# Rebalanced evacuation of turned probabilities over the last four graphs, and a split, pipelined tail for the final graph

A Trainium2 kernel in raw Bass, reviewed for correctness before it was run.

## The reference

~~~python
import numpy as np
import jax
import jax.numpy as jnp
def _softmax(x, axis=-1):
    return jax.nn.softmax(x, axis=axis)
def _gelu(x):
    return jax.nn.gelu(x, approximate=True)
def _silu(x):
    return jax.nn.silu(x)
def _sigmoid(x):
    return jax.nn.sigmoid(x)
def _layernorm(x, axis=-1, eps=1e-05):
    m = jnp.mean(x, axis=axis, keepdims=True)
    v = jnp.var(x, axis=axis, keepdims=True)
    return (x - m) / jnp.sqrt(v + eps)
def _scatter_add(tgt, idx, src, axis=0):
    return tgt.at[idx].add(src)
def _segment_sum(src, seg, n):
    return jax.ops.segment_sum(src, seg, n)
kernel_name = 'mk_adj_resnorm_d1_adj_r2_4fe635'
def setup_inputs(seed: int=0):
    np.random.seed(seed)
    _w = jnp.asarray
    def _rec_inputs():
        import jax
        import jax.numpy as jnp
        _gk = jax.random.key(seed)
        x = 7.22e-05 + 1 * jax.random.normal(jax.random.fold_in(_gk, 1), (32, 256, 256), jnp.float32)
        _a = jax.random.bernoulli(jax.random.fold_in(_gk, 2), 0.0625, (32, 256, 256))
        _a = jnp.logical_or(_a, jnp.swapaxes(_a, -1, -2))
        _a = jnp.logical_or(_a, jnp.eye(256, dtype=bool))
        _af = _a.astype(jnp.float32)
        _af = _af * jax.random.uniform(jax.random.fold_in(_gk, 3), (32, 256, 256), jnp.float32, 0.05, 1)
        adj = _af
        return (x, adj)
    x, adj = _rec_inputs()
    def _L0_gnn_setup():
        import jax, jax.numpy as jnp
        import numpy as np
        EMBED_DIM = 256
        NUM_HEADS = 8
        HEAD_DIM = EMBED_DIM // NUM_HEADS
        SCALE = HEAD_DIM ** (-0.5)
        B, S = (16, 512)
        key = jax.random.key(seed)
        ks = jax.random.split(key, 12)
        init = lambda k, shape: jax.random.normal(k, shape, dtype=jnp.float32) * EMBED_DIM ** (-0.5)
        return {'x': jax.random.normal(ks[0], (B, S, EMBED_DIM), dtype=jnp.float32), 'adj_matrix': jax.random.uniform(ks[1], (B, S, S), dtype=jnp.float32), 'bond_matrix': jax.random.uniform(ks[2], (B, S, S), dtype=jnp.float32), 'Wq': init(ks[3], (EMBED_DIM, EMBED_DIM)), 'bq': jnp.zeros((EMBED_DIM,), jnp.float32), 'Wk': init(ks[4], (EMBED_DIM, EMBED_DIM)), 'bk': jnp.zeros((EMBED_DIM,), jnp.float32), 'Wv': init(ks[5], (EMBED_DIM, EMBED_DIM)), 'bv': jnp.zeros((EMBED_DIM,), jnp.float32), 'Wo': init(ks[6], (EMBED_DIM, EMBED_DIM)), 'bo': jnp.zeros((EMBED_DIM,), jnp.float32), 'seq_len': S}
    _L0_gnn_all = _L0_gnn_setup()
    _L0_gnn_in = {k: v for k, v in _L0_gnn_all.items() if k in ('Wq', 'bq', 'Wk', 'bk', 'Wv', 'bv', 'Wo', 'bo')}
    del _L0_gnn_all
    return {'x': x, 'adj': adj, 'L0_gnn_Wq': _L0_gnn_in['Wq'], 'L0_gnn_bq': _L0_gnn_in['bq'], 'L0_gnn_Wk': _L0_gnn_in['Wk'], 'L0_gnn_bk': _L0_gnn_in['bk'], 'L0_gnn_Wv': _L0_gnn_in['Wv'], 'L0_gnn_bv': _L0_gnn_in['bv'], 'L0_gnn_Wo': _L0_gnn_in['Wo'], 'L0_gnn_bo': _L0_gnn_in['bo']}
def reference(x, adj, L0_gnn_Wq, L0_gnn_bq, L0_gnn_Wk, L0_gnn_bk, L0_gnn_Wv, L0_gnn_bv, L0_gnn_Wo, L0_gnn_bo):
    import jax
    import jax.numpy as jnp
    def _L0_gnn_ref(x, adj_matrix, bond_matrix, Wq, bq, Wk, bk, Wv, bv, Wo, bo, seq_len):
        import jax, jax.numpy as jnp
        import numpy as np
        EMBED_DIM = 256
        NUM_HEADS = 8
        HEAD_DIM = EMBED_DIM // NUM_HEADS
        SCALE = HEAD_DIM ** (-0.5)
        B, S = (16, 512)
        b = x.shape[0]
        def proj(W, bias):
            y = jnp.einsum('bse,fe->bsf', x, W) + bias
            return y.reshape(b, seq_len, NUM_HEADS, HEAD_DIM).transpose(0, 2, 1, 3)
        q, k, v = (proj(Wq, bq), proj(Wk, bk), proj(Wv, bv))
        scores = jnp.einsum('bhqd,bhkd->bhqk', q, k) * SCALE
        mask = (adj_matrix + bond_matrix)[:, None, :, :]
        scores = scores * mask
        attn = jax.nn.softmax(scores, axis=-1)
        ctx = jnp.einsum('bhqk,bhkd->bhqd', attn, v)
        ctx = ctx.transpose(0, 2, 1, 3).reshape(b, seq_len, EMBED_DIM)
        return jnp.einsum('bse,fe->bsf', ctx, Wo) + bo
    x = _layernorm(x + _L0_gnn_ref(x, adj, adj, L0_gnn_Wq, L0_gnn_bq, L0_gnn_Wk, L0_gnn_bk, L0_gnn_Wv, L0_gnn_bv, L0_gnn_Wo, L0_gnn_bo, 256), axis=-1)
    return x
_drawn_inputs = setup_inputs
def setup_inputs(seed=0):
    import zlib
    import numpy as np
    out = dict(_drawn_inputs(seed))
    spreads = {'L0_gnn_bq': (0.0, 0.457),
     'L0_gnn_bk': (0.0, 0.57),
     'L0_gnn_bv': (0.0, 0.1),
     'L0_gnn_bo': (0.0, 0.1)}
    factors = {}
    for name, (base, spread) in spreads.items():
        noise = np.random.default_rng([zlib.crc32(name.encode()), seed]).standard_normal(out[name].shape)
        drawn = base * np.exp(spread * noise) if base else spread * noise
        out[name] = jnp.asarray(drawn.astype(out[name].dtype))
    for name, factor in factors.items():
        out[name] = (out[name] * factor).astype(out[name].dtype)
    return out
~~~

## The kernel before

This version passed the check below.

~~~python
from contextlib import ExitStack
import concourse.bass as bass
from concourse import mybir
from concourse.alu_op_type import AluOpType as ALU
ACT = mybir.ActivationFunctionType
AXIS = mybir.AxisListType
F32 = mybir.dt.float32
F32R = mybir.dt.float32r
P = 128
B, S, E = 32, 256, 256
H, D = 8, 32
T = S // P
J = P // D
PAIRS = B // 2
EPS = 1e-5
LOWEST = -3.4028234e38
FACTOR = 2.0 * float(D) ** -0.5
RING = 4
TURNED = 12
KQ_SLOTS = {(0, 5): (0, 0), (0, 6): (0, 1), (1, 0): (1, 0), (1, 3): (1, 1),
            (1, 5): (2, 0), (1, 6): (2, 1), (0, 0): (3, 0), (0, 3): (3, 1)}
KQ_CUT_SLOTS = {(0, 7): 0, (1, 4): 1, (1, 7): 2, (0, 4): 3}
X_SLOTS = {(0, 1): 0, (0, 2): 1}
ON_ACT = (0, 4)
TERMS = [(a, b, t) for a, b in ((0, 0), (0, 1), (1, 0)) for t in range(T)]
def build(nc, x, x_t, adj, adj_t, wq, wk, wv, wo, bq, bk, bv, bo, out):
    ctx = ExitStack()
    with ctx:
        def sb(name, shape, dt=F32):
            return ctx.enter_context(nc.sbuf_tensor(name, shape, dt))
        def bank(name):
            return ctx.enter_context(nc.psum_tensor(name, [P, 512], F32))
        def sem(name):
            return ctx.enter_context(nc.semaphore(name))
        xt = sb("xt", [P, T, 2 * S])
        xt_parts = sb("xt_parts", [P, 2, 2, T, 2 * S], F32R)
        xr = sb("xr", [P, 2, 2, T, E])
        adj_rows = sb("adj_rows", [P, 2, 2, T, S])
        w_parts = sb("w_parts", [P, 2, 4, T, E], F32R)
        b_q, b_k, b_v = (sb(f"b_{n}", [P, T]) for n in "qkv")
        b_o = sb("b_o", [1, E])
        bias = sb("bias", [P, E])
        whole = sb("whole", [P, 2, 512])
        parts = sb("parts", [P, 4, T * 512], F32R)
        stack = sb("stack", [P, 2, 2, J, T * 512], F32R)
        v = sb("v", [P, 2, 2, T, E])
        top = sb("top", [P, 2, H, T])
        low_top = sb("low_top", [P, 2, H, T])
        sums = sb("sums", [P, 2, T, H])
        shares = sb("shares", [P, T, H])
        probs = sb("probs", [P, RING, T * S])
        turned_probs = sb("turned_probs", [P, TURNED, T * S])
        wide = sb("wide", [P, T, H, D])
        inverse = sb("inverse", [P, 2 * S])
        context = sb("context", [P, 2 * S])
        ctx_parts = sb("ctx_parts", [P, 2, 2, 2, S], F32R)
        y = sb("y", [P, 2, T, E])
        stats = sb("stats", [P, T, 6])
        mean_var = sb("mean_var", [P, T, 2])
        scale = sb("scale", [P, 4, T])
        result = sb("result", [P, 2, T, E])
        ident = sb("ident", [P, P])
        ones = sb("ones", [1, P])
        w_whole = turned_probs[:, 8:12, :].rearrange("p w (t e) -> p w t e", t=T)
        row_bank = [bank(f"row_bank{n}") for n in range(2)]
        turn_bank = [bank(f"turn_bank{n}") for n in range(2)]
        ctx_bank = bank("ctx_bank")
        inv_bank = bank("inv_bank")
        proj_bank = bank("proj_bank")
        out_bank = bank("out_bank")
        weight_in = [sem(f"weight_in_{n}") for n in "kqvo"]
        biases_in = sem("biases_in")
        x_in, adj_in, stored = (
            [sem(f"{name}{n}") for n in range(2)] for name in ("x_in", "adj_in", "stored"))
        xt_first = [sem(f"xt_first{t}") for t in range(T)]
        xt_in, xt_high, xt_low = sem("xt_in"), sem("xt_high"), sem("xt_low")
        wk_high, wk_low = sem("wk_high"), sem("wk_low")
        w_high, w_cut = sem("w_high"), sem("w_cut")
        stacked = [[[sem(f"stacked{n}_{w}_{j}") for j in range(J)] for w in "kq"] for n in range(2)]
        cleared, ident_cleared, ident_ready = sem("cleared"), sem("ident_cleared"), sem("ident_ready")
        bias_made, bias_ready = sem("bias_made"), sem("bias_ready")
        kq_made, kq_out, kq_high, kq_low = sem("kq_made"), sem("kq_out"), sem("kq_high"), sem("kq_low")
        v_made, v_ready = sem("v_made"), sem("v_ready")
        rows_made, rows_used, top_ready = sem("rows_made"), sem("rows_used"), sem("top_ready")
        probs_ready, turned = sem("probs_ready"), sem("turned")
        moved_dve, moved_act = sem("moved_dve"), sem("moved_act")
        shares_ready, widened, inv_made = sem("shares_ready"), sem("widened"), sem("inv_made")
        ctx_made, inverted, ctx_ready = sem("ctx_made"), sem("inverted"), sem("ctx_ready")
        ctx_high, ctx_low = sem("ctx_high"), sem("ctx_low")
        out_made, y_ready, stats_ready, mean_ready = (
            sem("out_made"), sem("y_ready"), sem("stats_ready"), sem("mean_ready"))
        var_added, sd_inverted, scale_ready = sem("var_added"), sem("sd_inverted"), sem("scale_ready")
        x_ready, result_ready = sem("x_ready"), sem("result_ready")
        def flat(tile):
            return tile.rearrange("p a b c -> p (a b c)")
        out_d = out.rearrange("b (t p) e -> b p t e", p=P)
        def wait(eng, what, value):
            if value > 0:
                eng.wait_ge(what, value)
        def head(pair, which, o, b):
            j, t = o // T, o % T
            return stack[:, pair % 2, which, j, t * 512 + b * S:t * 512 + (b + 1) * S]
        def kq_bank(c):
            return (*row_bank, *turn_bank)[c]
        def wait_moved(eng, g, o):
            if o < 0:
                g, o = g - 1, o + H
            if o in ON_ACT:
                wait(eng, moved_act, len(ON_ACT) * g + ON_ACT.index(o) + 1)
            else:
                wait(eng, moved_dve, (H - len(ON_ACT)) * g + o + 1 - sum(n < o for n in ON_ACT))
        def run_steps(step):
            for g in range(B + 3):
                step(g)
        def is_graph(g):
            return 0 <= g < B
        def is_pair(g):
            return 0 <= g // 2 < PAIRS
        def kq_ahead(g, o):
            return 3 if g % 2 else 4 if o >= 5 else 2
        def parted(a, n):
            order = "p t (c d j) -> p (t c) j d" if n < 2 else "p t (c j d) -> p (t c) j d"
            return w_parts[:, a, n].rearrange(order, c=T, j=J)
        def whole_weights(n):
            return w_whole[:, n].rearrange("p t (c j d) -> p (t c) j d", c=T, j=J)
        def parted_k(a, t):
            return w_parts[:, a, 0, t].rearrange("p (c d j) -> p c j d", c=T, j=J)
        def whole_k(t):
            return w_whole[:, 0, t].rearrange("p (c j d) -> p c j d", c=T, j=J)
        def fill(eng, pair, which, j):
            for n in range(2):
                if which == 0:
                    if pair == 0:
                        eng.wait_ge((kq_high, kq_low)[n], 2)
                    source = parts[j::J, n:n + 1, :].to_broadcast([D, 2, T * 512])
                else:
                    source = parts[j::J, 2:4, :]
                eng.dma_start(stack[n::2, pair % 2, which, j, :].bitcast(F32),
                              source.bitcast(F32)).then_inc(stacked[pair % 2][which][j], 16)
        block = ctx.enter_context(nc.Block())
        @block.sync
        def _(sp):
            for t in range(T):
                sp.dma_start(xt[:, t, :], x_t[0][:, t * 2 * S:(t + 1) * 2 * S]).then_inc(xt_first[t], 16)
            sp.dma_start(w_whole[:, 1], wq).then_inc(weight_in[1], 16)
            for tile, bias_dram in ((b_k, bk), (b_q, bq)):
                sp.dma_start(tile[:], bias_dram.rearrange("(j d) t -> d j t", j=J)).then_inc(biases_in, 16)
            for n, dram in ((2, wv), (3, wo)):
                sp.dma_start(w_whole[:, n], dram).then_inc(weight_in[n], 16)
            for tile, dram in ((b_v, bv), (b_o, bo)):
                sp.dma_start(tile[:], dram).then_inc(biases_in, 16)
            def load_x_t(pair):
                sp.wait_ge(xt_low, 2 * pair)
                sp.dma_start(xt[:].rearrange("p t s -> p (t s)"), x_t[pair]).then_inc(xt_in, 16)
            def fill_stacks(pair):
                for which in range(2):
                    sp.wait_ge(kq_low, 4 * pair + 2 * which + 2)
                    for j in range(J):
                        if pair > 1:
                            sp.wait_ge(rows_made, 8 * (2 * pair - 3) + 2 * j + 2)
                        fill(sp, pair, which, j)
            def step(g):
                if g % 2 == 0:
                    return
                if is_pair(g + 5):
                    load_x_t((g + 5) // 2)
                if is_pair(g + 3):
                    fill_stacks((g + 3) // 2)
            load_x_t(1)
            for j in range(J):
                fill(sp, 0, 0, j)
            load_x_t(2)
            sp.wait_ge(kq_low, 4)
            for j in range(J // 2, J):
                fill(sp, 0, 1, j)
            fill_stacks(1)
            run_steps(step)
        @block.tensor
        def _(pe):
            def rows(n, o):
                if o % T == 0:
                    for which in range(2):
                        pe.wait_ge(stacked[(n // 2) % 2][which][o // T],
                                   (n // 4) * 32 + 32)
                wait(pe, rows_used, 8 * n + o - 1)
                if n == 0 and o == 0:
                    pe.wait_ge(kq_low, 4)
                q, key = head(n // 2, 1, o, n % 2), head(n // 2, 0, o, n % 2)
                for t in range(T):
                    last = nc.tensor.matmul(row_bank[o % 2][:, t * S:(t + 1) * S], q[:, t * P:(t + 1) * P], key,
                                            start=(t == 0), stop=True, skip_group_check=True)
                last.then_inc(rows_made, 1)
            def turn_probs(g, o):
                pe.wait_ge(probs_ready, 8 * g + o + 1)
                if g == 0 and o == 0:
                    pe.wait_ge(ident_ready, 1)
                wait_moved(pe, g, o - 2)
                for t in range(T):
                    for c in range(T):
                        last = nc.tensor.transpose(turn_bank[o % 2][:, c * S + t * P:c * S + (t + 1) * P],
                                                   probs[:, o % RING, t * S + c * P:t * S + (c + 1) * P], ident[:])
                last.then_inc(turned, 1)
            def project_first(which, order):
                for c, (b, a, t) in order:
                    if which == 0:
                        pe.wait_ge((xt_high, xt_low)[b], t + 1)
                        pe.wait_ge((wk_high, wk_low)[a], t + 1)
                    else:
                        pe.wait_ge((w_high, w_cut)[a], 1)
                    chunk = 2 * which + c
                    last = nc.tensor.matmul(kq_bank(chunk)[:], w_parts[:, a, which, t, c * P:(c + 1) * P],
                                            xt_parts[:, 0, b, t, :], start=((b, a, t) == TERMS[0]),
                                            stop=((b, a, t) == TERMS[-1]), skip_group_check=True)
                    if (b, a, t) == TERMS[-1]:
                        last.then_inc(kq_made, 1)
            def project_kq(pair, c, half_):
                if c == 0:
                    pe.wait_ge((xt_high, xt_low)[half_], 2 * pair + 2)
                if half_ == 0:
                    wait(pe, kq_out, 4 * (pair - 1) + c)
                features = slice((c % 2) * P, (c % 2 + 1) * P)
                terms = len(TERMS) // 2
                for n, (b, a, t) in enumerate(TERMS[half_ * terms:(half_ + 1) * terms]):
                    last = nc.tensor.matmul(proj_bank[:], w_parts[:, a, c // 2, t, features],
                                            xt_parts[:, pair % 2, b, t, :], start=(half_ == 0 and n == 0),
                                            stop=(half_ == 1 and n == terms - 1), skip_group_check=True)
                if half_ == 1:
                    last.then_inc(kq_made, 1)
            def project_v(n):
                if n == 0:
                    pe.wait_ge(w_high, 2)
                    pe.wait_ge(w_cut, 2)
                wait(pe, y_ready, n - 3)
                wait(pe, v_ready, n)
                for tile in range(T):
                    nodes = slice((n % 2) * S + tile * P, (n % 2) * S + (tile + 1) * P)
                    for i, (a, c, t) in enumerate(TERMS):
                        last = nc.tensor.matmul(out_bank[:, tile * E:(tile + 1) * E],
                                                xt_parts[:, (n // 2) % 2, a, t, nodes],
                                                w_parts[:, c, 2, t, :], start=(tile == 0 and i == 0),
                                                stop=(i == len(TERMS) - 1), skip_group_check=True)
                last.then_inc(v_made, 1)
            def turn_shares(g):
                pe.wait_ge(widened, g + 1)
                if g == 0:
                    pe.wait_ge(bias_ready, 1)
                wait(pe, inverted, g)
                for half_ in range(2):
                    for t in range(T):
                        last = nc.tensor.transpose(inv_bank[:, half_ * S + t * P:half_ * S + (t + 1) * P],
                                                   wide[:, t, J * half_:J * (half_ + 1), :].rearrange("p h d -> p (h d)"),
                                                   ident[:])
                last.then_inc(inv_made, 1)
            def weigh_v(g):
                pe.wait_ge(v_ready, g + 1)
                wait(pe, ctx_ready, g)
                for o in (H - 1, *ON_ACT):
                    wait_moved(pe, g, o)
                for half_ in range(2):
                    for t in range(T):
                        for o in range(J * half_, J * half_ + J):
                            c = D * (o % J)
                            last = nc.tensor.matmul(ctx_bank[c:c + D, half_ * S:(half_ + 1) * S],
                                                    v[:, (g // 2) % 2, g % 2, t, o * D:(o + 1) * D],
                                                    turned_probs[:, (H * g + o) % TURNED, t * S:(t + 1) * S], start=(t == 0),
                                                    stop=(t == T - 1), tile_position=(0, c), skip_group_check=True)
                last.then_inc(ctx_made, 1)
            def project_out(g):
                pe.wait_ge(ctx_low, g + 1)
                pe.wait_ge(v_ready, min(g + 4, B))
                wait(pe, y_ready, g)
                for n in range(T):
                    nodes = slice(n * P, (n + 1) * P)
                    for i, (a, b, f) in enumerate(TERMS):
                        last = nc.tensor.matmul(out_bank[:, n * E:(n + 1) * E], ctx_parts[:, g % 2, a, f, nodes],
                                                w_parts[:, b, 3, f, :], start=(n == 0 and i == 0),
                                                stop=(i == len(TERMS) - 1), skip_group_check=True)
                last.then_inc(out_made, 1)
            def make_bias():
                pe.wait_ge(cleared, 1)
                pe.wait_ge(biases_in, 4 * 16)
                pe.wait_ge(weight_in[3], 16)
                nc.tensor.matmul(inv_bank[:, 0:E], ones[0:1, :], b_o[:], start=True, stop=False)
                for f in range(T):
                    last = nc.tensor.matmul(inv_bank[:, 0:E], b_v[:, f:f + 1].to_broadcast([P, P]),
                                            w_whole[:, 3, f, :], start=False, stop=(f == T - 1))
                last.then_inc(bias_made, 1)
            project_first(0, [(c, term) for term in TERMS for c in range(T)])
            project_first(1, [(c, term) for c in range(T) for term in TERMS])
            project_v(0)
            make_bias()
            for half_ in range(2):
                project_kq(1, 0, half_)
            rows(0, 0)
            rows(0, 1)
            for half_ in range(2):
                project_kq(1, 1, half_)
            rows(0, 2)
            rows(0, 3)
            for half_ in range(2):
                project_kq(1, 2, half_)
            def step(g):
                for o in range(H):
                    if is_graph(g):
                        turn_probs(g, o)
                    if o < 4 and is_graph(g):
                        rows(g, o + 4)
                    if o >= 4 and is_graph(g + 1):
                        rows(g + 1, o - 4)
                    if (g % 2, o) in KQ_SLOTS:
                        ahead = kq_ahead(g, o)
                        if is_pair(g + ahead):
                            project_kq((g + ahead) // 2, *KQ_SLOTS[g % 2, o])
                    if o == 1 and g == 0:
                        project_v(1)
                    if o == 1 and is_graph(g - 1):
                        weigh_v(g - 1)
                    if o == 2 and is_graph(g - 1):
                        turn_shares(g - 1)
                    if o == 4 and is_graph(g + 2):
                        project_v(g + 2)
                    if o == 7 and is_graph(g - 1):
                        project_out(g - 1)
            run_steps(step)
        @block.vector
        def _(dve):
            def reduce_rows(n, o):
                if o == 0:
                    dve.wait_ge(adj_in[(n // 2) % 2], (n // 4) * 16 + 16)
                wait(dve, turned, 8 * n + o - RING + 1)
                dve.wait_ge(rows_made, 8 * n + o + 1)
                for t in range(T):
                    last = nc.vector.tensor_tensor_reduce(
                        probs[:, o % RING, t * S:(t + 1) * S], row_bank[o % 2][:, t * S:(t + 1) * S],
                        adj_rows[:, (n // 2) % 2, n % 2, t, :], FACTOR, LOWEST, ALU.mult, ALU.max,
                        top[:, n % 2, o, t:t + 1])
                last.then_inc(rows_used, 1)
            def lower_top(n, o):
                dve.wait_ge(rows_used, 8 * n + o + 1)
                nc.vector.tensor_reduce(low_top[:, n % 2, o, :], top[:, n % 2, o, :].unsqueeze(2), AXIS.X, ALU.max,
                                        negate=True).then_inc(top_ready, 1)
            def move_turned(g, o):
                dve.wait_ge(turned, 8 * g + o + 1)
                wait(dve, ctx_made, (H * g + o - TURNED) // H + 1)
                nc.vector.tensor_copy(turned_probs[:, (H * g + o) % TURNED, :], turn_bank[o % 2][:]).then_inc(moved_dve, 1)
            def divide(g):
                dve.wait_ge(probs_ready, H * g + H)
                wait(dve, widened, g)
                nc.vector.reciprocal(shares[:], sums[:, g % 2]).then_inc(shares_ready, 1)
            def scale_context(g):
                dve.wait_ge(ctx_made, g + 1)
                dve.wait_ge(inverted, g + 1)
                wait(dve, ctx_low, g)
                nc.vector.tensor_tensor(context[:], ctx_bank[:], inverse[:], ALU.mult).then_inc(ctx_ready, 1)
            def add_residual(g):
                dve.wait_ge(out_made, g + 1)
                dve.wait_ge(x_ready, g + 1)
                wait(dve, result_ready, g - 1)
                nc.vector.tensor_tensor(y[:, g % 2].rearrange("p t e -> p (t e)"), out_bank[:],
                                        xr[:, (g // 2) % 2, g % 2].rearrange("p t e -> p (t e)"),
                                        ALU.add).then_inc(y_ready, 1)
            def row_stats(g, t):
                dve.wait_ge(y_ready, g + 1)
                nc.vector.bn_stats(stats[:, t, :], y[:, g % 2, t, :]).then_inc(stats_ready, 1)
            def aggregate(g):
                dve.wait_ge(stats_ready, T * (g + 1))
                wait(dve, scale_ready, g)
                for t in range(T):
                    last = nc.vector.bn_aggr(mean_var[:, t, :], stats[:, t, :])
                last.then_inc(mean_ready, 1)
            nc.vector.memset(scale[:, 1, :], -0.5)
            nc.vector.memset(ones[:], 1.0).then_inc(cleared, 1)
            def low_weights(n):
                dve.wait_ge(w_high, n)
                nc.vector.tensor_tensor(parted(1, n), whole_weights(n), parted(0, n).bitcast(F32),
                                        ALU.subtract).then_inc(w_cut, 1)
            def low_first(c):
                dve.wait_ge(kq_high, c + 1)
                tile = parts[:, 2 * (c // 2):2 * (c // 2) + 2, (c % 2) * 512:(c % 2 + 1) * 512]
                nc.vector.scalar_tensor_tensor(tile[:, 1], kq_bank(c)[:], (b_k if c < 2 else b_q)[:, c % 2:c % 2 + 1],
                                               tile[:, 0].bitcast(F32), ALU.add, ALU.subtract).then_inc(kq_low, 1)
            dve.wait_ge(weight_in[0], 16)
            for t in range(T):
                nc.vector.tensor_copy(parted_k(0, t), whole_k(t)).then_inc(wk_high, 1)
            for t in range(T):
                dve.wait_ge(wk_high, t + 1)
                nc.vector.tensor_tensor(parted_k(1, t), whole_k(t), parted_k(0, t).bitcast(F32),
                                        ALU.subtract).then_inc(wk_low, 1)
            for t in range(T):
                dve.wait_ge(xt_high, t + 1)
                nc.vector.tensor_tensor(xt_parts[:, 0, 1, t, :], xt[:, t, :], xt_parts[:, 0, 0, t, :].bitcast(F32),
                                        ALU.subtract).then_inc(xt_low, 1)
            low_weights(1)
            low_first(0)
            low_first(1)
            low_weights(2)
            low_first(2)
            low_first(3)
            low_weights(3)
            dve.wait_ge(bias_made, 1)
            nc.vector.tensor_copy(bias[:], inv_bank[:, 0:E]).then_inc(bias_ready, 1)
            for o in range(3):
                reduce_rows(0, o)
                lower_top(0, o)
            def step(g):
                for o in range(H):
                    if o < 5 and is_graph(g):
                        reduce_rows(g, o + 3)
                    if o >= 5 and is_graph(g + 1):
                        reduce_rows(g + 1, o - 5)
                    if is_graph(g) and o not in ON_ACT:
                        move_turned(g, o)
                    if o < 5 and is_graph(g):
                        lower_top(g, o + 3)
                    if o >= 5 and is_graph(g + 1):
                        lower_top(g + 1, o - 5)
                    if o == 0 and is_graph(g - 2):
                        add_residual(g - 2)
                    if o in (1, 2) and is_graph(g - 2):
                        row_stats(g - 2, o - 1)
                    if o == 3 and is_graph(g - 2):
                        aggregate(g - 2)
                    if o == 4 and is_graph(g - 1):
                        scale_context(g - 1)
                    if o == 6 and is_graph(g):
                        divide(g)
            run_steps(step)
        @block.scalar
        def _(act):
            def load_masks(pair):
                wait(act, rows_used, 16 * (pair - 1))
                act.dma_start(flat(adj_rows[:, pair % 2]), adj[pair]).then_inc(adj_in[pair % 2], 16)
            def load_x(pair):
                wait(act, y_ready, 2 * (pair - 1))
                act.dma_start(flat(xr[:, pair % 2]), x[pair]).then_inc(x_in[pair % 2], 16)
            def exp(n, o):
                act.wait_ge(top_ready, 8 * n + o + 1)
                for t in range(T):
                    tile = probs[:, o % RING, t * S:(t + 1) * S]
                    last = nc.scalar.activation(tile, tile, ACT.Exp, bias=low_top[:, n % 2, o, t:t + 1],
                                                accum_out=sums[:, n % 2, t, o:o + 1])
                last.then_inc(probs_ready, 1)
            def move_turned(g, o):
                act.wait_ge(turned, 8 * g + o + 1)
                wait(act, ctx_made, (H * g + o - TURNED) // H + 1)
                if g == 1:
                    act.wait_ge(bias_ready, 1)
                nc.scalar.copy(turned_probs[:, (H * g + o) % TURNED, :], turn_bank[o % 2][:]).then_inc(moved_act, 1)
            def copy_inverse(g):
                act.wait_ge(inv_made, g + 1)
                wait(act, ctx_ready, g)
                nc.scalar.copy(inverse[:], inv_bank[:]).then_inc(inverted, 1)
            def cut_x(pair, t):
                if pair == 0:
                    act.wait_ge(xt_first[t], 16)
                elif t == 0:
                    act.wait_ge(xt_in, 16 * pair)
                    wait(act, v_made, 2 * pair - 2)
                nc.scalar.copy(xt_parts[:, pair % 2, 0, t, :], xt[:, t, :]).then_inc(xt_high, 1)
            def read_kq(pair, c):
                act.wait_ge(kq_made, 4 * pair + c + 1)
                wait(act, kq_low, 4 * pair + c - 1)
                b = (b_k if c < 2 else b_q)[:, c % 2:c % 2 + 1]
                nc.scalar.activation(whole[:, c % 2, :], proj_bank[:], ACT.Identity, bias=b).then_inc(kq_out, 1)
            def high_first(c):
                act.wait_ge(kq_made, c + 1)
                if c == 0:
                    act.wait_ge(biases_in, 4 * 16)
                b = (b_k if c < 2 else b_q)[:, c % 2:c % 2 + 1]
                nc.scalar.activation(parts[:, 2 * (c // 2), (c % 2) * 512:(c % 2 + 1) * 512], kq_bank(c)[:],
                                     ACT.Identity, bias=b).then_inc(kq_high, 1)
            def high_weights(n):
                act.wait_ge(weight_in[n], 16)
                nc.scalar.copy(parted(0, n), whole_weights(n)).then_inc(w_high, 1)
            def copy_v(n):
                act.wait_ge(v_made, n + 1)
                nc.scalar.copy(v[:, (n // 2) % 2, n % 2].rearrange("p t e -> p (t e)"),
                               out_bank[:]).then_inc(v_ready, 1)
            def store(g):
                act.wait_ge(result_ready, g + 1)
                act.dma_start(out_d[g], result[:, g % 2]).then_inc(stored[g % 2], 16)
            for n in range(2):
                act.sem_inc(stored[n], 16)
            act.dma_start(w_whole[:, 0], wk).then_inc(weight_in[0], 16)
            nc.scalar.preload_act_table_set("natural_log_exp_and_others")
            for t in range(T):
                cut_x(0, t)
            high_weights(1)
            high_weights(2)
            load_masks(0)
            high_first(0)
            high_first(1)
            high_weights(3)
            high_first(2)
            high_first(3)
            for t in range(T):
                cut_x(1, t)
            act.wait_ge(kq_low, 4)
            for j in range(J // 2):
                fill(act, 0, 1, j)
            copy_v(0)
            read_kq(1, 0)
            exp(0, 0)
            exp(0, 1)
            read_kq(1, 1)
            read_kq(1, 2)
            def step(g):
                for o in range(H):
                    if o < 6 and is_graph(g):
                        exp(g, o + 2)
                    if o >= 6 and is_graph(g + 1):
                        exp(g + 1, o - 6)
                    if is_graph(g) and o in ON_ACT:
                        move_turned(g, o)
                    if o == 1 and g % 2 == 0 and is_pair(g + 2):
                        load_masks((g + 2) // 2)
                    if o == 2 and g % 2 == 0 and is_pair(g):
                        load_x(g // 2)
                    if (g % 2, o) in KQ_CUT_SLOTS:
                        ahead = kq_ahead(g, o)
                        if is_pair(g + ahead):
                            read_kq((g + ahead) // 2, KQ_CUT_SLOTS[g % 2, o])
                    if o == 2 and g == 0:
                        copy_v(1)
                    if o == 3 and is_graph(g - 1):
                        copy_inverse(g - 1)
                    if o == 5 and is_graph(g + 2):
                        copy_v(g + 2)
                    if (g % 2, o) in X_SLOTS and is_pair(g + 4):
                        cut_x((g + 4) // 2, X_SLOTS[g % 2, o])
                    if o == 2 and is_graph(g - 3):
                        store(g - 3)
            run_steps(step)
            for n in range(2):
                act.wait_ge(stored[n], 16 * (B // 2) + 16)
        @block.gpsimd
        def _(pool):
            def cut_kq(pair, c):
                cut = slice((c % 2) * 512, (c % 2 + 1) * 512)
                pool.wait_ge(kq_out, 4 * (pair - 1) + c + 1)
                if c % 2 == 0:
                    for j in range(J):
                        pool.wait_ge(stacked[(pair - 1) % 2][c // 2][j], ((pair - 1) // 2 + 1) * 32)
                nc.gpsimd.tensor_copy(parts[:, 2 * (c // 2), cut], whole[:, c % 2, :]).then_inc(kq_high, 1)
                pool.wait_ge(kq_high, 4 * pair + c + 1)
                nc.gpsimd.tensor_tensor(parts[:, 2 * (c // 2) + 1, cut], whole[:, c % 2, :],
                                        parts[:, 2 * (c // 2), cut].bitcast(F32),
                                        ALU.subtract).then_inc(kq_low, 1)
            def low_x(pair, t):
                pool.wait_ge(xt_high, 2 * pair + t + 1)
                nc.gpsimd.tensor_tensor(xt_parts[:, pair % 2, 1, t, :], xt[:, t, :], xt_parts[:, pair % 2, 0, t, :].bitcast(F32),
                                        ALU.subtract).then_inc(xt_low, 1)
            def spread_shares(g):
                pool.wait_ge(shares_ready, g + 1)
                wait(pool, inv_made, g)
                nc.gpsimd.tensor_copy(wide[:].rearrange("p t h d -> p (t h) d"),
                                      shares[:].rearrange("p t h -> p (t h)").unsqueeze(2).to_broadcast([P, T * H, D])
                                      ).then_inc(widened, 1)
            def cut_context(g):
                high, low = (ctx_parts[:, g % 2, n].rearrange("p f s -> p (f s)") for n in range(2))
                pool.wait_ge(ctx_ready, g + 1)
                wait(pool, out_made, g - 1)
                nc.gpsimd.tensor_copy(high, context[:]).then_inc(ctx_high, 1)
                pool.wait_ge(ctx_high, g + 1)
                nc.gpsimd.tensor_tensor(low, context[:], high.bitcast(F32), ALU.subtract).then_inc(ctx_low, 1)
            def add_bias(pair, b):
                if b == 0:
                    if pair == 0:
                        pool.wait_ge(bias_ready, 1)
                    pool.wait_ge(x_in[pair % 2], (pair // 2) * 16 + 16)
                tile = xr[:, pair % 2, b]
                nc.gpsimd.tensor_tensor(tile, tile, bias[:].unsqueeze(1).to_broadcast([P, T, E]),
                                        ALU.add).then_inc(x_ready, 1)
            def make_scale(g):
                pool.wait_ge(mean_ready, g + 1)
                wait(pool, result_ready, g)
                nc.gpsimd.tensor_scalar(scale[:, 0, :], mean_var[:, :, 1], EPS, 1.0, ALU.add,
                                        ALU.mult).then_inc(var_added, 1)
                pool.wait_ge(var_added, g + 1)
                nc.gpsimd.tensor_tensor(scale[:, 2, :], scale[:, 0, :], scale[:, 1, :],
                                        ALU.pow).then_inc(sd_inverted, 1)
                pool.wait_ge(sd_inverted, 2 * g + 1)
                nc.gpsimd.tensor_tensor(scale[:, 3, :], mean_var[:, :, 0], scale[:, 2, :],
                                        ALU.mult).then_inc(sd_inverted, 1)
                pool.wait_ge(sd_inverted, 2 * g + 2)
                nc.gpsimd.tensor_scalar(scale[:, 3, :], scale[:, 3, :], -1.0, 0.0, ALU.mult,
                                        ALU.add).then_inc(scale_ready, 1)
            def normalise(g):
                pool.wait_ge(scale_ready, g + 1)
                pool.wait_ge(stored[g % 2], g // 2 * 16 + 16)
                for t in range(T):
                    last = nc.gpsimd.tensor_scalar(result[:, g % 2, t, :], y[:, g % 2, t, :], scale[:, 2, t:t + 1],
                                                   scale[:, 3, t:t + 1], ALU.mult, ALU.add)
                last.then_inc(result_ready, 1)
            nc.gpsimd.memset(ident[:], 0.0).then_inc(ident_cleared, 1)
            pool.wait_ge(ident_cleared, 1)
            nc.gpsimd.affine_select(out=ident[:], in_=ident[:], compare_op=ALU.not_equal, fill=1.0, base=0,
                                    pattern=[[-1, P]], channel_multiplier=1).then_inc(ident_ready, 1)
            for t in range(T):
                low_x(1, t)
            for c in range(3):
                cut_kq(1, c)
            def step(g):
                for o in range(H):
                    if o == 7 and is_graph(g):
                        spread_shares(g)
                    if (g % 2, o) in X_SLOTS and is_pair(g + 4):
                        low_x((g + 4) // 2, X_SLOTS[g % 2, o])
                    if o == 2 and is_graph(g - 1):
                        add_bias((g - 1) // 2, (g - 1) % 2)
                    if o == 4 and is_graph(g - 1):
                        cut_context(g - 1)
                    if (g % 2, o) in KQ_CUT_SLOTS:
                        ahead = kq_ahead(g, o)
                        if is_pair(g + ahead):
                            cut_kq((g + ahead) // 2, KQ_CUT_SLOTS[g % 2, o])
                    if o == 5 and is_graph(g - 2):
                        make_scale(g - 2)
                        normalise(g - 2)
            run_steps(step)
def kernel(x, adj, L0_gnn_Wq, L0_gnn_bq, L0_gnn_Wk, L0_gnn_bk, L0_gnn_Wv, L0_gnn_bv, L0_gnn_Wo, L0_gnn_bo):
    import numpy as np
    import concourse.bacc as bacc
    from concourse.bass_utils import run_bass_kernel_spmd
    def rows_in(w):
        return np.ascontiguousarray(w.transpose().reshape(T, P, -1).transpose(1, 0, 2))
    def by_tile(w):
        return w.reshape(J, T, D, -1).transpose(1, 0, 2, 3).reshape(w.shape)
    def pairs(a, order):
        a = a.reshape(PAIRS, 2, T, P, -1).transpose((0, 3, 1, 2, 4) if order == "b t" else (0, 3, 2, 1, 4))
        return np.ascontiguousarray(a.reshape(PAIRS, P, -1))
    x, adj = np.asarray(x), np.asarray(adj)
    wq, wk, wv, wo = (np.asarray(w) for w in (L0_gnn_Wq, L0_gnn_Wk, L0_gnn_Wv, L0_gnn_Wo))
    bq, bk, bv, bo = (np.asarray(b) for b in (L0_gnn_bq, L0_gnn_bk, L0_gnn_bv, L0_gnn_bo))
    data = {
        "x": pairs(x, "b t"),
        "x_t": pairs(x.transpose(0, 2, 1), "t b"),
        "adj": pairs(adj, "b t"),
        "adj_t": pairs(adj.transpose(0, 2, 1), "b t"),
        "wq": rows_in(by_tile(wq)),
        "wk": rows_in(by_tile(wk)),
        "wv": rows_in(wv),
        "wo": rows_in(wo),
        "bq": np.ascontiguousarray(by_tile(bq).reshape(T, P).transpose()),
        "bk": np.ascontiguousarray(by_tile(bk).reshape(T, P).transpose()),
        "bv": np.ascontiguousarray(bv.reshape(T, P).transpose()),
        "bo": bo.reshape(1, E),
    }
    nc = bacc.Bacc("TRN2", target_bir_lowering=False, num_devices=1)
    args = [nc.dram_tensor(f"in_{n}", a.shape, F32, kind="ExternalInput").ap() for n, a in data.items()]
    out = nc.dram_tensor("out", (B, S, E), F32, kind="ExternalOutput").ap()
    build(nc, *args, out)
    r = run_bass_kernel_spmd(nc, [{f"in_{n}": a for n, a in data.items()}], core_ids=[0])
    return r.results[0]["out"]
~~~

## The change

The change shortens the end of the kernel. In the last four graphs ScalarE takes more of the copies of turned probabilities out of PSUM, through a per-graph `ON_ACT` table. The final graph leaves the common pipeline: its context is weighed into two banks, scaled, cut and projected half by half, and each node tile is then added, measured, normalised on VectorE and stored from the sync queue. Its shares are spread and turned earlier, so that the inverse is ready sooner.

~~~diff
--- before.py
+++ after.py
@@ -20,9 +20,10 @@
 KQ_SLOTS = {(0, 5): (0, 0), (0, 6): (0, 1), (1, 0): (1, 0), (1, 3): (1, 1),
             (1, 5): (2, 0), (1, 6): (2, 1), (0, 0): (3, 0), (0, 3): (3, 1)}
 KQ_CUT_SLOTS = {(0, 7): 0, (1, 4): 1, (1, 7): 2, (0, 4): 3}
 X_SLOTS = {(0, 1): 0, (0, 2): 1}
-ON_ACT = (0, 4)
+ON_ACT = {g: (0, 4) for g in range(B)} | {B - 4: (0, 3, 6), B - 3: (0, 3, 6), B - 2: (0, 2, 4, 6), B - 1: (0, 2, 4, 6)}
+LAST = B - 1
 TERMS = [(a, b, t) for a, b in ((0, 0), (0, 1), (1, 0)) for t in range(T)]
 def build(nc, x, x_t, adj, adj_t, wq, wk, wv, wo, bq, bk, bv, bo, out):
     ctx = ExitStack()
     with ctx:
@@ -57,8 +58,9 @@
         y = sb("y", [P, 2, T, E])
         stats = sb("stats", [P, T, 6])
         mean_var = sb("mean_var", [P, T, 2])
         scale = sb("scale", [P, 4, T])
+        last_scale = sb("last_scale", [P, 2, T])
         result = sb("result", [P, 2, T, E])
         ident = sb("ident", [P, P])
         ones = sb("ones", [1, P])
         w_whole = turned_probs[:, 8:12, :].rearrange("p w (t e) -> p w t e", t=T)
@@ -90,8 +92,12 @@
         out_made, y_ready, stats_ready, mean_ready = (
             sem("out_made"), sem("y_ready"), sem("stats_ready"), sem("mean_ready"))
         var_added, sd_inverted, scale_ready = sem("var_added"), sem("sd_inverted"), sem("scale_ready")
         x_ready, result_ready = sem("x_ready"), sem("result_ready")
+        last_weighed, last_ctx, last_high, last_low = (
+            sem("last_weighed"), sem("last_ctx"), sem("last_high"), sem("last_low"))
+        last_out, last_y, last_stats, last_mean = sem("last_out"), sem("last_y"), sem("last_stats"), sem("last_mean")
+        last_var, last_sd, last_result, last_stored = sem("last_var"), sem("last_sd"), sem("last_result"), sem("last_stored")
         def flat(tile):
             return tile.rearrange("p a b c -> p (a b c)")
         out_d = out.rearrange("b (t p) e -> b p t e", p=P)
         def wait(eng, what, value):
@@ -104,12 +110,19 @@
             return (*row_bank, *turn_bank)[c]
         def wait_moved(eng, g, o):
             if o < 0:
                 g, o = g - 1, o + H
-            if o in ON_ACT:
-                wait(eng, moved_act, len(ON_ACT) * g + ON_ACT.index(o) + 1)
+            if g < 0:
+                return
+            on_act = ON_ACT[g]
+            act_before = sum(len(ON_ACT[n]) for n in range(g))
+            if o in on_act:
+                wait(eng, moved_act, act_before + on_act.index(o) + 1)
             else:
-                wait(eng, moved_dve, (H - len(ON_ACT)) * g + o + 1 - sum(n < o for n in ON_ACT))
+                wait(eng, moved_dve, H * g - act_before + o + 1 - sum(n < o for n in on_act))
+        def weighed(g, half_):
+            return proj_bank if g == LAST and half_ == 1 else ctx_bank
+        last_banks = (out_bank, row_bank[1])
         def run_steps(step):
             for g in range(B + 3):
                 step(g)
         def is_graph(g):
@@ -174,8 +187,12 @@
             for j in range(J // 2, J):
                 fill(sp, 0, 1, j)
             fill_stacks(1)
             run_steps(step)
+            for t in range(T):
+                sp.wait_ge(last_result, t + 1)
+                sp.dma_start(out_d[LAST][:, t], result[:, LAST % 2, t]).then_inc(last_stored, 16)
+            sp.wait_ge(last_stored, T * 16)
         @block.tensor
         def _(pe):
             def rows(n, o):
                 if o % T == 0:
@@ -253,18 +270,22 @@
                 last.then_inc(inv_made, 1)
             def weigh_v(g):
                 pe.wait_ge(v_ready, g + 1)
                 wait(pe, ctx_ready, g)
-                for o in (H - 1, *ON_ACT):
+                if g == LAST:
+                    pe.wait_ge(kq_out, 4 * (PAIRS - 1))
+                for o in (H - 1, *ON_ACT[g]):
                     wait_moved(pe, g, o)
                 for half_ in range(2):
                     for t in range(T):
                         for o in range(J * half_, J * half_ + J):
                             c = D * (o % J)
-                            last = nc.tensor.matmul(ctx_bank[c:c + D, half_ * S:(half_ + 1) * S],
+                            last = nc.tensor.matmul(weighed(g, half_)[c:c + D, half_ * S:(half_ + 1) * S],
                                                     v[:, (g // 2) % 2, g % 2, t, o * D:(o + 1) * D],
                                                     turned_probs[:, (H * g + o) % TURNED, t * S:(t + 1) * S], start=(t == 0),
                                                     stop=(t == T - 1), tile_position=(0, c), skip_group_check=True)
+                    if g == LAST and half_ == 0:
+                        last.then_inc(last_weighed, 1)
                 last.then_inc(ctx_made, 1)
             def project_out(g):
                 pe.wait_ge(ctx_low, g + 1)
                 pe.wait_ge(v_ready, min(g + 4, B))
@@ -275,8 +296,21 @@
                         last = nc.tensor.matmul(out_bank[:, n * E:(n + 1) * E], ctx_parts[:, g % 2, a, f, nodes],
                                                 w_parts[:, b, 3, f, :], start=(n == 0 and i == 0),
                                                 stop=(i == len(TERMS) - 1), skip_group_check=True)
                 last.then_inc(out_made, 1)
+            def project_last():
+                pe.wait_ge(y_ready, LAST)
+                pe.wait_ge(rows_used, H * B)
+                for f in range(T):
+                    for n in range(T):
+                        for a, b in ((0, 0), (0, 1), (1, 0)):
+                            pe.wait_ge((last_high, last_low)[a], f + 1)
+                            last = nc.tensor.matmul(last_banks[n][:, 0:E],
+                                                    ctx_parts[:, LAST % 2, a, f, n * P:(n + 1) * P], w_parts[:, b, 3, f, :],
+                                                    start=(f == 0 and a == 0 and b == 0),
+                                                    stop=(f == T - 1 and a == 1), skip_group_check=True)
+                        if f == T - 1:
+                            last.then_inc(last_out, 1)
             def make_bias():
                 pe.wait_ge(cleared, 1)
                 pe.wait_ge(biases_in, 4 * 16)
                 pe.wait_ge(weight_in[3], 16)
@@ -312,16 +346,21 @@
                         if is_pair(g + ahead):
                             project_kq((g + ahead) // 2, *KQ_SLOTS[g % 2, o])
                     if o == 1 and g == 0:
                         project_v(1)
+                    if o == 1 and g - 1 == LAST:
+                        turn_shares(g - 1)
                     if o == 1 and is_graph(g - 1):
                         weigh_v(g - 1)
-                    if o == 2 and is_graph(g - 1):
+                    if o == 2 and is_graph(g - 1) and g - 1 != LAST:
                         turn_shares(g - 1)
                     if o == 4 and is_graph(g + 2):
                         project_v(g + 2)
                     if o == 7 and is_graph(g - 1):
-                        project_out(g - 1)
+                        if g - 1 == LAST:
+                            project_last()
+                        else:
+                            project_out(g - 1)
             run_steps(step)
         @block.vector
         def _(dve):
             def reduce_rows(n, o):
@@ -367,8 +406,44 @@
                 wait(dve, scale_ready, g)
                 for t in range(T):
                     last = nc.vector.bn_aggr(mean_var[:, t, :], stats[:, t, :])
                 last.then_inc(mean_ready, 1)
+            def scale_last(half_):
+                if half_ == 0:
+                    dve.wait_ge(last_weighed, 1)
+                    dve.wait_ge(inverted, LAST + 1)
+                    dve.wait_ge(ctx_low, LAST)
+                else:
+                    dve.wait_ge(ctx_made, LAST + 1)
+                part = slice(half_ * S, (half_ + 1) * S)
+                nc.vector.tensor_tensor(context[:, part], weighed(LAST, half_)[:, part], inverse[:, part], ALU.mult).then_inc(last_ctx, 1)
+            def low_last(half_):
+                dve.wait_ge(last_high, half_ + 1)
+                nc.vector.tensor_tensor(ctx_parts[:, LAST % 2, 1, half_, :], context[:, half_ * S:(half_ + 1) * S],
+                                        ctx_parts[:, LAST % 2, 0, half_, :].bitcast(F32), ALU.subtract).then_inc(last_low, 1)
+            def add_last(t):
+                dve.wait_ge(last_out, t + 1)
+                if t == 0:
+                    dve.wait_ge(x_ready, LAST + 1)
+                    dve.wait_ge(result_ready, LAST - 1)
+                nc.vector.tensor_tensor(y[:, LAST % 2, t, :], last_banks[t][:, 0:E],
+                                        xr[:, (LAST // 2) % 2, LAST % 2, t, :], ALU.add).then_inc(last_y, 1)
+            def stats_last(t):
+                dve.wait_ge(last_y, t + 1)
+                nc.vector.bn_stats(stats[:, t, :], y[:, LAST % 2, t, :]).then_inc(last_stats, 1)
+            def aggregate_last(t):
+                dve.wait_ge(last_stats, t + 1)
+                if t == 0:
+                    dve.wait_ge(scale_ready, LAST)
+                nc.vector.bn_aggr(mean_var[:, t, :], stats[:, t, :]).then_inc(last_mean, 1)
+            def normalise_last():
+                dve.wait_ge(last_mean, T)
+                nc.vector.tensor_scalar(last_scale[:, 0, :], mean_var[:, :, 1], EPS, None, ALU.add).then_inc(last_var, 1)
+                dve.wait_ge(last_sd, 1)
+                dve.wait_ge(stored[LAST % 2], LAST // 2 * 16 + 16)
+                for t in range(T):
+                    nc.vector.tensor_scalar(result[:, LAST % 2, t, :], y[:, LAST % 2, t, :], mean_var[:, t, 0:1],
+                                            last_scale[:, 1, t:t + 1], ALU.subtract, ALU.mult).then_inc(last_result, 1)
             nc.vector.memset(scale[:, 1, :], -0.5)
             nc.vector.memset(ones[:], 1.0).then_inc(cleared, 1)
             def low_weights(n):
                 dve.wait_ge(w_high, n)
@@ -407,25 +482,35 @@
                     if o < 5 and is_graph(g):
                         reduce_rows(g, o + 3)
                     if o >= 5 and is_graph(g + 1):
                         reduce_rows(g + 1, o - 5)
-                    if is_graph(g) and o not in ON_ACT:
+                    if is_graph(g) and o not in ON_ACT[g]:
                         move_turned(g, o)
                     if o < 5 and is_graph(g):
                         lower_top(g, o + 3)
                     if o >= 5 and is_graph(g + 1):
                         lower_top(g + 1, o - 5)
-                    if o == 0 and is_graph(g - 2):
+                    if o == 0 and 0 <= g - 2 < LAST:
                         add_residual(g - 2)
-                    if o in (1, 2) and is_graph(g - 2):
+                    if o in (1, 2) and 0 <= g - 2 < LAST:
                         row_stats(g - 2, o - 1)
-                    if o == 3 and is_graph(g - 2):
+                    if o == 3 and 0 <= g - 2 < LAST:
                         aggregate(g - 2)
-                    if o == 4 and is_graph(g - 1):
+                    if o == 4 and 0 <= g - 1 < LAST:
                         scale_context(g - 1)
                     if o == 6 and is_graph(g):
                         divide(g)
             run_steps(step)
+            for half_ in range(2):
+                scale_last(half_)
+            for half_ in range(2):
+                low_last(half_)
+            for t in range(T):
+                add_last(t)
+                stats_last(t)
+            for t in range(T):
+                aggregate_last(t)
+            normalise_last()
         @block.scalar
         def _(act):
             def load_masks(pair):
                 wait(act, rows_used, 16 * (pair - 1))
@@ -475,8 +560,14 @@
             def copy_v(n):
                 act.wait_ge(v_made, n + 1)
                 nc.scalar.copy(v[:, (n // 2) % 2, n % 2].rearrange("p t e -> p (t e)"),
                                out_bank[:]).then_inc(v_ready, 1)
+            def high_last(half_):
+                act.wait_ge(last_ctx, half_ + 1)
+                if half_ == 0:
+                    act.wait_ge(out_made, LAST - 1)
+                nc.scalar.copy(ctx_parts[:, LAST % 2, 0, half_, :], context[:, half_ * S:(half_ + 1) * S]
+                               ).then_inc(last_high, 1)
             def store(g):
                 act.wait_ge(result_ready, g + 1)
                 act.dma_start(out_d[g], result[:, g % 2]).then_inc(stored[g % 2], 16)
             for n in range(2):
@@ -509,9 +600,9 @@
                     if o < 6 and is_graph(g):
                         exp(g, o + 2)
                     if o >= 6 and is_graph(g + 1):
                         exp(g + 1, o - 6)
-                    if is_graph(g) and o in ON_ACT:
+                    if is_graph(g) and o in ON_ACT[g]:
                         move_turned(g, o)
                     if o == 1 and g % 2 == 0 and is_pair(g + 2):
                         load_masks((g + 2) // 2)
                     if o == 2 and g % 2 == 0 and is_pair(g):
@@ -527,13 +618,16 @@
                     if o == 5 and is_graph(g + 2):
                         copy_v(g + 2)
                     if (g % 2, o) in X_SLOTS and is_pair(g + 4):
                         cut_x((g + 4) // 2, X_SLOTS[g % 2, o])
-                    if o == 2 and is_graph(g - 3):
+                    if o == 4 and g - 1 == LAST:
+                        for half_ in range(2):
+                            high_last(half_)
+                    if o == 2 and 0 <= g - 3 < LAST:
                         store(g - 3)
             run_steps(step)
             for n in range(2):
-                act.wait_ge(stored[n], 16 * (B // 2) + 16)
+                act.wait_ge(stored[n], 16 * (B // 2 - (n == LAST % 2)) + 16)
         @block.gpsimd
         def _(pool):
             def cut_kq(pair, c):
                 cut = slice((c % 2) * 512, (c % 2 + 1) * 512)
@@ -591,8 +685,12 @@
                 for t in range(T):
                     last = nc.gpsimd.tensor_scalar(result[:, g % 2, t, :], y[:, g % 2, t, :], scale[:, 2, t:t + 1],
                                                    scale[:, 3, t:t + 1], ALU.mult, ALU.add)
                 last.then_inc(result_ready, 1)
+            def invert_last():
+                pool.wait_ge(last_var, 1)
+                nc.gpsimd.tensor_tensor(last_scale[:, 1, :], last_scale[:, 0, :], scale[:, 1, :],
+                                        ALU.pow).then_inc(last_sd, 1)
             nc.gpsimd.memset(ident[:], 0.0).then_inc(ident_cleared, 1)
             pool.wait_ge(ident_cleared, 1)
             nc.gpsimd.affine_select(out=ident[:], in_=ident[:], compare_op=ALU.not_equal, fill=1.0, base=0,
                                     pattern=[[-1, P]], channel_multiplier=1).then_inc(ident_ready, 1)
@@ -601,24 +699,25 @@
             for c in range(3):
                 cut_kq(1, c)
             def step(g):
                 for o in range(H):
-                    if o == 7 and is_graph(g):
+                    if o == (5 if g == LAST else 7) and is_graph(g):
                         spread_shares(g)
                     if (g % 2, o) in X_SLOTS and is_pair(g + 4):
                         low_x((g + 4) // 2, X_SLOTS[g % 2, o])
                     if o == 2 and is_graph(g - 1):
                         add_bias((g - 1) // 2, (g - 1) % 2)
-                    if o == 4 and is_graph(g - 1):
+                    if o == 4 and 0 <= g - 1 < LAST:
                         cut_context(g - 1)
                     if (g % 2, o) in KQ_CUT_SLOTS:
                         ahead = kq_ahead(g, o)
                         if is_pair(g + ahead):
                             cut_kq((g + ahead) // 2, KQ_CUT_SLOTS[g % 2, o])
-                    if o == 5 and is_graph(g - 2):
+                    if o == 5 and 0 <= g - 2 < LAST:
                         make_scale(g - 2)
                         normalise(g - 2)
             run_steps(step)
+            invert_last()
 def kernel(x, adj, L0_gnn_Wq, L0_gnn_bq, L0_gnn_Wk, L0_gnn_bk, L0_gnn_Wv, L0_gnn_bv, L0_gnn_Wo, L0_gnn_bo):
     import numpy as np
     import concourse.bacc as bacc
     from concourse.bass_utils import run_bass_kernel_spmd
~~~

## The check

The check is the build for the chip, then a run in the instruction-level simulator with its race detector on. The run must end, and the outputs must be finite and agree with the reference within bounds. The ways it can end:

A. it passes
B. a data race: two accesses to the same memory (SBUF, PSUM or DRAM) that nothing orders, a PSUM bank conflict among them
C. a semaphore race: a wait that different increments can meet, or an increment or clear that is not ordered with a wait and can change what the wait sees
D. deadlock or hang: instructions wait on each other for ever, whether the build finds the cycle, the simulator stops, or the run times out
E. NaN or inf turns up in an output or on the way
F. wrong values: finite, but they differ from the reference by more than the check allows
G. a read of memory that was never written or still holds another tile's data, or an access out of bounds
H. the build refuses the kernel: no space, an operand or instruction that the hardware rules do not allow, or a check of the builder such as low-precision accumulation
I. the chip stops the program with an error

## The review, before the run

**Move counts.** `wait_moved` now sums `len(ON_ACT[n])` over earlier graphs. The VectorE target `H * g - act_before + o + 1 - sum(n < o for n in on_act)` is the number of VectorE moves up to and including (g, o). A negative `o` steps back to the previous graph's own table, and g < 0 returns. `weigh_v` waits for head 7, always on VectorE, and for every ScalarE head, so all eight slots are covered. Reuse of `turned_probs` is still held by `ctx_made`, whichever engine copies.

**Order cycles from the new moves.** ScalarE's move (28, 3) comes before `copy_inverse(27)`. The turn it needs waits only on move (28, 1) and `exp(28, 3)`, and `turn_shares(27)` ahead of it needs `inverted` 27, not 28. Move (30, 2) needs `turn_probs(30, 2)`, behind `weigh_v(29)`, whose moves all belong to step 29. No cycle.

**Early `spread_shares(31)`.** GpSimd reaches it in step 31 at o = 5, before `make_scale(29)`; VectorE divides at o = 6. Before that divide, VectorE needs `scale_ready` 29, `result_ready` 28 and `ctx_low` 30, all from earlier steps. `store(28)` needs `normalise(28)`, from step 30. `widened` 31 and `inv_made` 31 also come earlier. No deadlock.

**Split context.** Half 0 goes to `ctx_bank`, guarded by `ctx_ready` 31. Half 1 goes to `proj_bank`, guarded by `kq_out` 60, which is 15 pairs times four reads. VectorE reads half 0 after `last_weighed` while TensorE writes the other bank. All 128 partitions of each half are written, with `start` at t = 0 in each quadrant.

**`context`, `inverse`, `ctx_parts`.** `scale_last(0)` waits `inverted` 32 and `ctx_low` 31, so `cut_context(30)` has finished with `context`. ScalarE waits `out_made` 30, hence `project_out(29)` has released slot 1. VectorE's low cut follows `last_high`, which carries that order on and also orders its read of `context`.

**`project_last`.** `y_ready` 31 frees `out_bank`; `rows_used` 256 frees `row_bank[1]`. Each tile has its own bank, so the two open groups cannot clear each other's written bits as the Trainium skill's PSUM page warns. `start` is true once per bank and the last term is (f = 1, a = 1). `last_out` rises to 1, then 2, and `add_last` waits for each in turn.

**Layer norm.** `y` slot 1 is free at `result_ready` 30, the residual arrives at `x_ready` 32, and `mean_var` is free at `scale_ready` 31. `stats_last` waits `last_y`, `aggregate_last` waits `last_stats`, and normalisation waits `last_mean` 2 and `last_sd`. `(y - mean) * rstd` is the right formula, and `last_scale[:, 0, :]` is complete before the GpSimd power.

**Stores.** `stored[1]` gets 16 plus fifteen odd stores, 256, which is both VectorE's wait and ScalarE's final wait. `stored[0]` ends at 272. SP waits for each `last_result`, and its only wait on `last_stored` is for the full total of 32.

**Skipped counters.** `ctx_ready`, `ctx_low`, `out_made`, `y_ready` and `result_ready` now stop at 31; no remaining wait asks for 32.

**Space and shapes.** SBUF totals roughly 206.4 thousand bytes per partition, under the 208 KiB that the Trainium skill's SBUF page gives as usable. There are 83 named semaphores. `out_d[LAST][:, t]` and `result[:, LAST % 2, t]` are both [128, 256]. `scale_last` and `add_last` take one PSUM input each.

**Least trust.** `tensor_scalar(..., EPS, None, ALU.add)` omits the second operation, where the older calls supplied a neutral one. The positional order is the same, and a single-operation form is most likely accepted. The next doubt is the transitive release of `ctx_parts` slot 1, which closes through `out_made` 30.

Chances: A 92%, B 2%, C 1%, D 1.5%, E 0.5%, F 1%, G 0.5%, H 1%, I 0.5%.

Forecast: A

## The result

The version passed the check. It also gave the right result on a Trainium2 chip.

## Which parts matter

Each of these was run through the same check:

- the change without its part at lines 178 to 267 (from `@block.tensor`) of the kernel before: deadlocked ("DeadlockException: Deadlock detected! / simulate(): machine quiescent with 20 timeline(s) still parked — deadlock: /   core 0 I-10676: parked on SemWait { wait: SyncWait { sync_type: semaphore, id: 159, ant_name: Some("ctx_ready"), wait_mode: sem_ge_imm, wait_value: Some(1), wait_reg: None }, receive_overhead_ns: 35 }")

## Why

The pass settles that the build accepts the kernel and that the simulator finds no race, hang or wrong value. The ordering argument behind that rests on the code, and one run with a part left out tests a piece of it.

**Per-graph move table.** `ON_ACT` changed from a tuple of heads to a dict keyed by graph, so every use needs a graph index. In `weigh_v` the new line is `for o in (H - 1, *ON_ACT[g]):`. The left-out part covers this function. The old line there, `for o in (H - 1, *ON_ACT):`, spreads the dict's keys 0 to 31.

Without the part, `weigh_v(0)` calls `wait_moved(pe, 0, o)` with o up to 31. At o = 8 the target is `8 + 1 - 2` = 7, met by head 1 of graph 1. At o = 9 it is 8, which needs VectorE's move of (1, 2).

On TensorE, `weigh_v(0)` stands in step 1 at o = 1, after `turn_probs(1, 1)` and before `turn_probs(1, 2)`. VectorE's move of (1, 2) waits for `turned` 11, which only `turn_probs(1, 2)` supplies. TensorE therefore waits for VectorE, and VectorE waits for an instruction behind that wait.

`ctx_made` never reaches 1, so `ctx_ready` never does. The tool text shows a wait on `ctx_ready` for 1, which fits. The message names only that wait, so the rest of the cycle is read from the code.

**Counts in `wait_moved`.** The running sum `act_before` keeps both targets exact when graphs give ScalarE 2, 3 or 4 heads. Keeping a fixed two per graph would have asked `moved_dve` for values above its final 186 in the last graph (not run).

**Second context bank.** Half 1 of the last graph goes to `proj_bank`. `pe.wait_ge(kq_out, 4 * (PAIRS - 1))` is 60: pairs 1 to 15 give four reads each, and pair 0 uses other banks. Asking for 64 would hang (not run). `last_weighed` is raised after half 0, so VectorE reads `ctx_bank` while TensorE writes a different bank.

**Slot 1 of `ctx_parts`.** ScalarE's `act.wait_ge(out_made, LAST - 1)` asks for 30, so `project_out(29)` has finished reading. VectorE's low cut waits only on `last_high`, which follows that wait. By the code, VectorE also waits for `out_made` 31 in `add_residual(30)` before `scale_last(0)` raises `last_ctx`, so the order does not hang on this wait alone (not run).

**Projection banks.** `last_banks = (out_bank, row_bank[1])` gives each node tile its own bank. The f loop is outermost, so both groups are open at once. By the Trainium skill's PSUM page, a second `start` in a shared bank would clear the first group's written bits. `y_ready` 31 and `rows_used` 256 free the two banks.

**Counters that stop early.** `ctx_ready`, `ctx_low`, `out_made`, `y_ready` and `result_ready` end at 31, because the last graph uses its own semaphores. The remaining waits ask for at most 31. ScalarE's final wait was lowered to match: `16 * (B // 2 - (n == LAST % 2)) + 16` is 256 for the odd slot. The old 272 would never come (not run).

**Early shares.** In step 31 GpSimd waits at o = 5 for VectorE's `divide(31)` at o = 6. What VectorE needs before it, such as `ctx_low` 30 and `scale_ready` 29, comes from GpSimd's step 30. `cut_context(30)` precedes the wait at o = 4.

The evidence does not show which of the new waits is strictly needed, nor whether the tail became faster. Only one part was left out, and that part covers several lines at once.

## On a chip

A simulator pass follows one modelled timing, and by the PSUM page named above two engines meeting in one bank and quadrant raise an error on silicon rather than stalling. Here the chip run gave the right result, so that doubt is answered for the run made. Other timings rest on the waits and program order in the code, in which the race detector found no gap.

## The review in hindsight

The forecast was right. The deciding steps were recomputing semaphore totals with real numbers (`kq_out` 60, `stored[1]` 256, the counters that stop at 31) and placing the new ScalarE moves and the early `spread_shares` in each engine's code order. The check that `weigh_v` waits "for every ScalarE head" rests on `ON_ACT[g]`, the line that the left-out run bears on.

The point given least trust, the `None` in `tensor_scalar(..., EPS, None, ALU.add)`, was left as "most likely accepted"; the pass settles it, while nothing in the code could.

One reuse was not named: `stats_last` overwrites `stats` after `aggregate(30)` has read it. Both are VectorE instructions, and `stats_last` waits for `last_y`, which `add_last` raises on a VectorE addition issued after `aggregate(30)`; the old `row_stats` waits for `y_ready` from `add_residual` after the previous `aggregate`, so it is safe in the same way.

## What to carry to other kernels

When a constant tuple becomes a table keyed by trip, look at every place that iterates it, counts it or tests membership: iterating a dict yields its keys and raises no error. Here leaving out one part brought back the old form of one such line, and that run deadlocked. When the last trip is moved out of a shared pipeline, list each counter that now stops one short and check the largest value any remaining wait asks for.
